# A change to a kernel

A Trainium2 kernel in raw Bass. Each change is traced through the code before it is run; then its result is given, and at the end why.

## The inputs

From the reference program:

~~~python
kernel_name = 'mk_recurrent_d4_jaxref_r8_28fdd6'
~~~

The reference program's inputs, by name, type and shape:

~~~text
L0_attn_x: float32 [4, 512, 128]
L0_attn_W_in: float32 [384, 128]
L0_attn_conv_w: float32 [192, 4]
L0_attn_conv_b: float32 [192]
L0_attn_W_gates: float32 [384, 192]
L0_attn_b_gates: float32 [384]
L0_attn_forget_base: float32 [192]
L0_attn_W_out: float32 [128, 192]
L0_ffn_weight: float32 [128, 128]
L0_ffn_disha: float32 [64, 128]
L1_attn_ln1_w: float32 [2, 128]
L1_attn_ln2_w: float32 [2, 128]
L1_attn_x_maa: float32 [2, 128]
L1_attn_w_maa: float32 [2, 128]
L1_attn_k_maa: float32 [2, 128]
L1_attn_v_maa: float32 [2, 128]
L1_attn_r_maa: float32 [2, 128]
L1_attn_g_maa: float32 [2, 128]
L1_attn_tm_w1: float32 [2, 128, 160]
L1_attn_tm_w2: float32 [2, 5, 32, 128]
L1_attn_td_w1: float32 [2, 128, 64]
L1_attn_td_w2: float32 [2, 64, 128]
L1_attn_time_decay: float32 [2, 2, 64]
L1_attn_time_first: float32 [2, 2, 64]
L1_attn_Wr: float32 [2, 128, 128]
L1_attn_Wk: float32 [2, 128, 128]
L1_attn_Wv: float32 [2, 128, 128]
L1_attn_Wo: float32 [2, 128, 128]
L1_attn_Wg: float32 [2, 128, 128]
L1_attn_gn_w: float32 [2, 128]
L1_attn_gn_b: float32 [2, 128]
L1_attn_ck_maa: float32 [2, 128]
L1_attn_cr_maa: float32 [2, 128]
L1_attn_cWk: float32 [2, 128, 384]
L1_attn_cWv: float32 [2, 384, 128]
L1_attn_cWr: float32 [2, 128, 128]
L1_attn_ln_out_w: float32 [128]
L1_ffn_Wqkv: float32 [6, 128, 3072]
L1_ffn_q_scale: float32 [6, 64]
L1_ffn_k_scale: float32 [6, 64]
L1_ffn_Wo: float32 [6, 1024, 128]
L1_ffn_ln_g: float32 [6, 128]
L1_ffn_ln_b: float32 [6, 128]
L1_ffn_W1: float32 [6, 128, 682]
L1_ffn_b1: float32 [6, 682]
L1_ffn_W2: float32 [6, 341, 128]
L1_ffn_b2: float32 [6, 128]
L2_attn_Wq: float32 [128, 128]
L2_attn_bq: float32 [128]
L2_attn_Wk: float32 [128, 128]
L2_attn_bk: float32 [128]
L2_attn_Wv: float32 [128, 128]
L2_attn_bv: float32 [128]
L2_attn_Wo: float32 [128, 128]
L2_attn_bo: float32 [128]
L2_ffn_gate_weight: float32 [16, 128]
L2_ffn_e_bias: float32 [16]
L2_ffn_gate_proj: float32 [16, 64, 128]
L2_ffn_up_proj: float32 [16, 64, 128]
L2_ffn_down_proj: float32 [16, 128, 64]
L3_attn_Wkqv: float32 [4, 128, 384]
L3_attn_Wm1: float32 [4, 128, 256]
L3_attn_bm1: float32 [4, 256]
L3_attn_Wm2: float32 [4, 128, 128]
L3_attn_bm2: float32 [4, 128]
L3_attn_gn_g: float32 [4, 128]
L3_attn_gn_b: float32 [4, 128]
L3_attn_Wf1: float32 [4, 128, 256]
L3_attn_bf1: float32 [4, 256]
L3_attn_Wf2: float32 [4, 256, 128]
L3_attn_bf2: float32 [4, 128]
L3_attn_ln_g: float32 [4, 128]
L3_attn_ln_b: float32 [4, 128]
L3_ffn_router_prob: float32 [4, 256, 4]
L3_ffn_norm_w: float32 [128]
L3_ffn_norm_b: float32 [128]
L3_ffn_q_w: float32 [128, 128]
L3_ffn_q_b: float32 [128]
L3_ffn_k_w: float32 [128, 128]
L3_ffn_k_b: float32 [128]
L3_ffn_v_w: float32 [128, 128]
L3_ffn_v_b: float32 [128]
L3_ffn_o_w: float32 [128, 128]
L3_ffn_o_b: float32 [128]
~~~

## The kernel

This version passes the check below. Parts that the changes do not touch are left out, as marked.

~~~python
from contextlib import ExitStack, contextmanager
import numpy as np
import concourse.bass as bass
from concourse import mybir
F32 = mybir.dt.float32
ALU = mybir.AluOpType
ACT = mybir.ActivationFunctionType
AX = mybir.AxisListType
P = 128
BATCH = 4
SEQ = 512
TOK = BATCH * SEQ
NSLAB = 20
LN_EPS = 1e-5
def offsets(parts):
    at, where = 0, {}
    for name, width in parts:
        where[name] = (at, width)
        at += width
    return where, at
CONST_PARTS = [("mean", P), ("ident", P), ("halves", P), ("mean_halves", P), ("tiny", 4), ("ones_row", P)]
# ... lines 22 to 41 left out
    def __init__(self, engine, sem, base=0, passed=None):
        self.engine, self.sem, self.base, self.n, self.passed = engine, sem, base, 0, passed
# ... lines 44 to 51 left out
def cols(b):
    return slice(b * SEQ, (b + 1) * SEQ)
RSQRT_SEED = 0x5F3759DF
def inverse_root(step, v, value, shifted, grown, root, done):
    whole = mybir.dt.int32
    step(v.tensor_scalar(shifted.bitcast(whole), value.bitcast(whole), 1, None, ALU.logical_shift_right))
    step(v.tensor_scalar(root.bitcast(whole), shifted.bitcast(whole), -1.0, float(RSQRT_SEED), ALU.mult, ALU.add))
# ... lines 59 to 65 left out
def layer_norm(nc, m, src, dst, gamma=None, beta=None, tag="ln", groups=1):
    ps, cen, sq = m.psum, m.slab(NSLAB - 1), m.slab(NSLAB - 2)
# ... lines 68 to 71 left out
    with phase(nc, f"{tag}_mean {tag}_centred {tag}_squared {tag}_var {tag}_own {tag}_root {tag}_spread {tag}_normed") as (
# ... lines 73 to 75 left out
        def part(h, i):
            return stats[h][:, 2 * n * i:2 * n * i + 2 * n]
        @block.tensor
        def _(pe):
            for b in range(BATCH):
                nc.tensor.matmul(ps[:, b, :], mean, src[:, cols(b)], start=True, stop=True).then_inc(mean_ready, 1)
            for b in range(BATCH):
                pe.wait_ge(squared, b + 1)
                for t in range(4):
                    at = slice(b * SEQ + t * P, b * SEQ + t * P + P)
                    last = nc.tensor.matmul(ps[:, 4 + b, groups * t:groups * t + groups], sq[:, at], average, start=True, stop=True)
                last.then_inc(var_ready, 1)
            for b in range(BATCH):
                pe.wait_ge(root_ready, b // 2 + 1)
                for t in range(4):
                    for g in range(groups):
                        c, wide = n * (b % 2) + groups * t + g, P // groups
                        root = part(b // 2, 3)[:, c:c + 1].broadcast_to([P, wide])
# ... lines 94 to 105 left out
        def _(dve):
            step = Chain(dve, own)
            def roots(h):
                dve.wait_ge(var_ready, 2 * h + 2)
                value, shifted, grown, root = (part(h, i) for i in range(4))
                step(nc.vector.tensor_scalar(value.rearrange("p (b t) -> p b t", b=2), variance(h), LN_EPS, None, ALU.add))
                inverse_root(step, nc.vector, value, shifted, grown, root, root_ready)
# ... lines 113 to 120 left out
            for b in range(BATCH):
                dve.wait_ge(mean_ready, b + 1)
                nc.vector.tensor_tensor(cen[:, cols(b)], src[:, cols(b)], ps[:, b, :], ALU.subtract).then_inc(centred, 1)
# ... lines 124 to 128 left out
def spread_norm(nc, m, src, dst, gamma=None, beta=None, tag="ln", mean=None, refine=True):
    ps, cen, sq, step = m.psum, m.slab(NSLAB - 1), m.slab(NSLAB - 2), m.slab(NSLAB - 3)
    mean = m.mean if mean is None else mean
    with phase(nc, f"{tag}_mean {tag}_centred {tag}_squared {tag}_var {tag}_std {tag}_own {tag}_normed") as (
            block, mean_ready, centred, squared, var_ready, std_ready, own, normed):
        @block.tensor
        def _(pe):
            for b in range(BATCH):
                nc.tensor.matmul(ps[:, b, :], mean, src[:, cols(b)], start=True, stop=True).then_inc(mean_ready, 1)
# ... lines 138 to 153 left out
        def _(dve):
            link = Chain(dve, own)
            for b in range(BATCH):
                dve.wait_ge(mean_ready, b + 1)
                nc.vector.tensor_tensor(cen[:, cols(b)], src[:, cols(b)], ps[:, b, :], ALU.subtract).then_inc(centred, 1)
# ... lines 159 to 186 left out
class Memory:
    def __init__(self, nc, ctx):
        self.nc = nc
        self.slabs = ctx.enter_context(nc.sbuf_tensor("slabs", [P, NSLAB * TOK], F32))
        where, width = offsets(CONST_PARTS)
        self.const = ctx.enter_context(nc.sbuf_tensor("constants", [P, width], F32))
        self.psum = ctx.enter_context(nc.psum_tensor("psum", [P, 8, 512], F32))
        self.masks = ctx.enter_context(nc.sbuf_tensor("window_masks", [P, 320], F32))[:, :]
        self.weights = ctx.enter_context(nc.sbuf_tensor("weights", [P, 5632], F32))
        def constant(name, rows=P):
            at, n = where[name]
# ... lines 198 to 201 left out
    def slab(self, i, n=1):
        return self.slabs[:, i * TOK:(i + n) * TOK]
def load(nc, pairs, tag):
    with phase(nc, f"{tag}_loaded") as (block, loaded):
        @block.sync
        def _(sp):
            for dst, src in pairs:
                sp.dma_start(dst, src).then_inc(loaded, 16)
            sp.wait_ge(loaded, 16 * len(pairs))
def block0(nc, m, ins, x):
    where, width = offsets(L0_PARTS)
    W = m.weights
    load(nc, [(W[:, 0:width], ins["L0"])], "l0")
    def w(name, a=0, n=None, rows=P):
        o, width = where[name]
# ... lines 217 to 219 left out
    ps = m.psum
# ... lines 221 to 355 left out
                nc.tensor.matmul(ps[:, b, :], w("w_out0", rows=HC), gate[0:HC, 0, cols(b)], start=True, stop=False)
                nc.tensor.matmul(ps[:, b, :], w("w_out1", rows=HC), gate[0:HC, 1, cols(b)],
                                 start=False, stop=True).then_inc(out_product, 1)
        @block.vector
        def _(dve):
            link = Chain(dve, out_step)
            for b in range(BATCH):
                dve.wait_ge(out_product, b + 1)
                link(nc.vector.scalar_tensor_tensor(out=ffn[:, cols(b)], in0=ffn[:, cols(b)], scalar=0.5, in1=ps[:, b, :],
                                                    op0=ALU.mult, op1=ALU.mult))
                link(nc.vector.tensor_tensor(x[:, cols(b)], x[:, cols(b)], ffn[:, cols(b)], ALU.add))
HEADS1, HD1 = 16, 64
PADSEQ = SEQ + 1
FF1 = 341
F1_PARTS = [("q", HEADS1 * HD1), ("k", HEADS1 * HD1), ("v", HEADS1 * HD1), ("out", HEADS1 * HD1), ("up", 6 * P), ("down", 3 * P),
            ("scales", 4 * HD1), ("ln_g", 1), ("ln_b", 1), ("b_up", 6), ("b_down", 1)]
FF1_ROWS = [P, P, FF1 - 2 * P]
REACH = 32
MASKED = -2.0 ** 120
WINDOW = 64
KEYS = WINDOW + REACH
STRIP = REACH + SEQ
HALF = HEADS1 // 2
PAIRS = HALF // 2
UNITS = 2 * (TOK // P)
GROUPED = 2 * PAIRS
def local_transformer(nc, m, ins, xn, g_out):
    where, width = offsets(F1_PARTS)
    W = m.slab(2, 3)[:, 0:width]
# ... lines 385 to 391 stand in the diff
        o, width = where[name]
        return W[0:rows, o + a:o + (a + n if n else width)]
    with phase(nc, "tables_loaded residual_padded") as (block, tables_loaded, residual_padded):
        @block.sync
        def _(sp):
            sp.dma_start(m.slab(5)[:, 0:1024], ins["rotary"]).then_inc(tables_loaded, 16)
            sp.dma_start(m.masks[:, 0:2 * KEYS], ins["masks"]).then_inc(tables_loaded, 16)
            sp.wait_ge(tables_loaded, 32)
        @block.vector
        def _(dve):
            nc.vector.memset(hA[:, :, 0:1], 0.0)
            nc.vector.memset(hB[:, :, 0:1], 0.0)
            nc.vector.tensor_copy(hA[:, :, 1:PADSEQ], xn.rearrange("p (b t) -> p b t", b=BATCH))
# ... lines 405 to 411 stand in the diff
            @block.sync
            def _(sp):
                sp.dma_start(W, ins["F1"][bass.ds(layer, 1)].rearrange("l p n -> (l p) n")).then_inc(layer_loaded, 16)
            @block.vector
            def _(dve):
                dve.wait_ge(layer_loaded, 16)
# ... lines 418 to 424 stand in the diff
    with phase(nc, "silu_done") as (block, silu_done):
# ... lines 426 to 439 stand in the diff
    sums = small[:, 0:16]
    logs, grown, root = (small[:, 16 + 16 * i:32 + 16 * i] for i in range(3))
    tops, denom, inverse, shifts = (small[:, 80 + 8 * i:88 + 8 * i] for i in range(4))
    v = [m.slab(16 + n // 2)[0:KEYS, 1024 * (n % 2):1024 * (n % 2) + 1024].rearrange("p (k d) -> p k d", k=2) for n in range(4)]
    tile_v = [m.slab(19)[:, 512 * n:512 * n + 512] for n in range(4)]
    contextT = [m.slab(18)[:, 1024 * n:1024 * n + 1024].rearrange("p (c k q) -> p c k q", c=2 * PAIRS, k=2) for n in range(2)]
# ... lines 446 to 455 stand in the diff
    def place(u):
        tile, half = u // 2, u % 2
        return tile // 4, tile % 4, half
    def moves(u):
        return 16 * sum(2 if place(n)[1] == 0 else 3 for n in range(u % 4, u + 1, 4))
    with phase(nc, "strip_ready qk_product qT_product kT_product v_product score_product pT_product pv_product out_product "
                   "squared logged rooted kT_copied qT_copied v_copied exp_done pT_copied context_copied "
                   "root_step unit_normed k_roped q_roped masked_step shift_ready inverted resid_done "
                   "rope_done probs_ready padded moved0 moved1 moved2 moved3") as (
            block, strip_ready, qk_product, qT_product, kT_product, v_product, score_product, pT_product, pv_product, out_product,
            squared, logged, rooted, kT_copied, qT_copied, v_copied, exp_done, pT_copied, context_copied,
            root_step, unit_normed, k_roped, q_roped, masked_step, shift_ready, inverted, resid_done,
            rope_done, probs_ready, padded, *moved):
        @block.sync
        def _(sp):
            for u in range(UNITS):
                b, t, half = place(u)
                sp.wait_ge(v_copied, u + 1)
                if u >= 4:
                    sp.wait_ge(pv_product, u - 3)
                sp.dma_start(v[u % 4][:, 1, :], tile_v[u % 4][REACH:P, :]).then_inc(moved[u % 4], 16)
                sp.dma_start(v[u % 4][REACH:KEYS, 0, :], tile_v[u % 4][0:WINDOW, :]).then_inc(moved[u % 4], 16)
                if t:
                    sp.dma_start(v[u % 4][0:REACH, 0, :], tile_v[(u - 2) % 4][P - REACH:P, :]).then_inc(moved[u % 4], 16)
            for n in range(4):
                sp.wait_ge(moved[n], moves(UNITS - 4 + n))
        @block.tensor
        def _(pe):
            def project(u):
                b, t, half = place(u)
                pe.wait_ge(strip_ready, 2 * b + 2)
                if u >= 1:
                    pe.wait_ge(unit_normed, u)
                tokens = shifted[:, b, REACH + t * P:REACH + t * P + P]
                for i, name in enumerate(("q", "k")):
                    last = nc.tensor.matmul(ps[:, i, :], tokens, w(name, 512 * half, 512), start=True, stop=True)
                last.then_inc(qk_product, 1)
            def turn_queries(u):
                pe.wait_ge(q_roped, u + 1)
                if u >= 1:
                    pe.wait_ge(kT_copied, u)
                for c in range(PAIRS):
                    last = nc.tensor.transpose(ps[:, 6, c * P:c * P + P], roped[:, 2 * c:2 * c + 2, :], m.ident)
# ... lines 499 to 505 stand in the diff
            def values(u):
                b, t, half = place(u)
                if u >= 1:
                    pe.wait_ge(v_copied, u)
                if u >= 4:
                    pe.wait_ge(resid_done, (u - 2) // 2)
                tokens = shifted[:, b, REACH + t * P:REACH + t * P + P]
                nc.tensor.matmul(V, tokens, w("v", 512 * half, 512), start=True, stop=True).then_inc(v_product, 1)
# ... lines 514 to 526 stand in the diff
                if u >= 1 or part:
                    pe.wait_ge(pT_copied, 2 * u + part)
                for n in range(4):
                    last = nc.tensor.transpose(ps[0:KEYS, 7, n * P:n * P + P], probs[:, 4 * part + n, :], m.ident)
                last.then_inc(pT_product, 1)
            def weigh(u):
                pe.wait_ge(pT_copied, 2 * u + 2)
                pe.wait_ge(moved[u % 4], moves(u))
                if u >= 1:
                    pe.wait_ge(context_copied, u)
                for n in range(GROUPED):
                    c, k = n // 2, n % 2
# ... lines 539 to 545 stand in the diff
                pe.wait_ge(context_copied, u + 1)
                pe.wait_ge(v_copied, min(u + 3, UNITS))
                if tile >= 1:
                    pe.wait_ge(resid_done, tile)
                for c in range(2 * PAIRS):
                    last = nc.tensor.matmul(OUT, w("out", c * P, P), contextT[tile % 2][:, c, :, :], start=(c == 0), stop=(c == 2 * PAIRS - 1))
                last.then_inc(out_product, 1)
            for i in range(UNITS + 7):
                if i < UNITS:
                    project(i)
                if 0 <= i - 5 < UNITS:
                    weigh(i - 5)
                if 0 <= i - 4 < UNITS:
                    turn_probs(i - 4, 0)
                if 0 <= i - 2 < UNITS:
                    turn_keys(i - 2)
                if 0 <= i - 6 < UNITS and i % 2 == 1:
                    project_out(i - 6)
                if 0 <= i - 4 < UNITS:
                    turn_probs(i - 4, 1)
                if 0 <= i - 3 < UNITS:
                    values(i - 3)
                if 0 <= i - 2 < UNITS:
                    score(i - 2)
                if 0 <= i - 1 < UNITS:
                    turn_queries(i - 1)
        @block.scalar
        def _(act):
            def square(u):
                act.wait_ge(qk_product, u + 1)
                if u >= 1:
                    act.wait_ge(root_step, ROOT_STEPS * (u - 1) + 1)
                nc.scalar.activation(squares, QK, ACT.Square).then_inc(squared, 1)
            def root_of_sum(u):
                act.wait_ge(root_step, ROOT_STEPS * u + 2)
                nc.scalar.activation(logs, sums, ACT.Ln, scale=LIFT).then_inc(logged, 1)
                act.wait_ge(logged, u + 1)
                nc.scalar.activation(root, logs, ACT.Exp, scale=-0.5).then_inc(rooted, 1)
            def copy_context(u):
                tile, half = u // 2, u % 2
                act.wait_ge(pv_product, u + 1)
                if tile >= 2 and half == 0:
                    act.wait_ge(out_product, tile - 1)
                out = contextT[tile % 2][:, PAIRS * half:PAIRS * half + PAIRS, :, :]
                nc.scalar.activation(out, CT.rearrange("p (c k q) -> p c k q", c=PAIRS, k=2), ACT.Copy).then_inc(context_copied, 1)
            def copy_keys(u):
                b, t, half = place(u)
                act.wait_ge(kT_product, u + 1)
                nc.scalar.activation(kT[:, PAIRS * half:PAIRS * half + PAIRS, REACH + t * P:REACH + t * P + P], KT, ACT.Copy).then_inc(kT_copied, 1)
            def copy_queries(u):
# ... lines 596 to 604 stand in the diff
                    act.wait_ge(moved[u % 4], moves(u - 4))
                    act.wait_ge(moved[(u - 2) % 4], moves(u - 2))
                nc.scalar.activation(tile_v[u % 4], V, ACT.Copy).then_inc(v_copied, 1)
            def copy_probs(u, part):
# ... lines 609 to 615 stand in the diff
                    act.wait_ge(pT_product, 2 * u)
                for n in range(GROUPED):
                    last = nc.scalar.activation(probs[:, n, :], masked[:, n, :], ACT.Exp, bias=shifts[:, n:n + 1], scale=8.0,
                                                accum_out=denom[:, n:n + 1])
                last.then_inc(exp_done, 1)
            nc.scalar.preload_act_table_set("natural_log_exp_and_others")
            for i in range(UNITS + 6):
                if i < UNITS:
                    square(i)
                if 0 <= i - 5 < UNITS:
                    copy_context(i - 5)
                if 0 <= i - 4 < UNITS:
                    copy_probs(i - 4, 0)
                if 0 <= i - 2 < UNITS:
                    copy_keys(i - 2)
                if i < UNITS:
                    root_of_sum(i)
                if 0 <= i - 3 < UNITS:
                    exponential(i - 3)
                if 0 <= i - 4 < UNITS:
                    copy_probs(i - 4, 1)
                if 0 <= i - 3 < UNITS:
                    copy_values(i - 3)
                if 0 <= i - 1 < UNITS:
                    copy_queries(i - 1)
        @block.vector
        def _(dve):
            def fill_strip(b):
                for half, start in ((slice(0, 64), 1), (slice(64, P), 0)):
                    nc.vector.tensor_copy(shifted[half, b, REACH:STRIP], hA[half, b, start:start + SEQ]).then_inc(strip_ready, 1)
# ... lines 646 to 650 left out
            def residual(u):
                b, t, half = place(u)
                dve.wait_ge(out_product, u // 2 + 1)
                at = slice(t * P + 1, t * P + 1 + P)
                nc.vector.tensor_tensor(hB[:, b, at], hA[:, b, at], OUT, ALU.add).then_inc(resid_done, 1)
            def sum_squares(u):
                step = Chain(dve, root_step, ROOT_STEPS * u)
                dve.wait_ge(squared, u + 1)
                step(nc.vector.tensor_reduce(sums, squares, axis=AX.X, op=ALU.add))
                nc.vector.tensor_scalar(sums, sums, 1e-24, None, ALU.max).then_inc(root_step, 1)
            def normalise(u):
                step = Chain(dve, root_step, ROOT_STEPS * u + 2)
                dve.wait_ge(rooted, u + 1)
                step(nc.vector.tensor_tensor(grown, root, sums, ALU.mult))
                step(nc.vector.scalar_tensor_tensor(out=grown, in0=grown, scalar=-0.5 * LIFT, in1=root, op0=ALU.mult, op1=ALU.mult))
                step(nc.vector.scalar_tensor_tensor(out=root, in0=grown, scalar=1.5, in1=root, op0=ALU.add, op1=ALU.mult))
                if u >= 1:
                    dve.wait_ge(rope_done, 4 * u)
                scale = root.rearrange("p (h o) -> p h o", o=1).broadcast_to([P, 16, HD1])
                nc.vector.tensor_tensor(normed, QK, scale, ALU.mult).then_inc(unit_normed, 1)
            def rope(u, side, done):
                dve.wait_ge(rope_done, 4 * u + 2 * side + 2)
                if u >= 1:
                    dve.wait_ge(kT_product if side else qT_product, u)
                at = slice(8 * side, 8 * side + 8)
                swapped = sines[:, at, :].rearrange("p h (s i) -> p h s i", s=2)[:, :, ::-1, :]
                nc.vector.tensor_tensor(roped[:, at, :].rearrange("p h (s i) -> p h s i", s=2),
                                        cosines[:, at, :].rearrange("p h (s i) -> p h s i", s=2), swapped, ALU.add).then_inc(done, 1)
            def mask_scores(u):
                b, t, half = place(u)
# ... lines 681 to 695 stand in the diff
                dve.wait_ge(masked_step, MAX_STEPS * u + 2)
                nc.vector.tensor_scalar(shifts, tops, -8.0, None, ALU.mult).then_inc(shift_ready, 1)
            for b in range(BATCH):
                fill_strip(b)
            nc.vector.memset(kT[:, :, 0:REACH], 0.0).then_inc(padded, 1)
            for i in range(UNITS + 7):
                if 0 <= i - 4 < UNITS:
                    total(i - 4)
                if 0 <= i - 2 < UNITS:
                    rope(i - 2, 1, k_roped)
                if 0 <= i - 3 < UNITS:
                    mask_scores(i - 3)
                if i < UNITS:
                    sum_squares(i)
                if 0 <= i - 6 < UNITS and i % 2 == 1:
                    residual(i - 6)
                if 0 <= i - 1 < UNITS:
                    rope(i - 1, 0, q_roped)
                if i < UNITS:
                    normalise(i)
        @block.gpsimd
        def _(pool):
            def finish_probs(u):
                pool.wait_ge(inverted, u + 1)
                scale = inverse.rearrange("p (n o) -> p n o", o=1).broadcast_to([P, GROUPED, KEYS])
                nc.gpsimd.tensor_tensor(probs, probs, scale, ALU.mult).then_inc(probs_ready, 1)
            def rope(u):
                b, t, half = place(u)
                pool.wait_ge(unit_normed, u + 1)
                for side in range(2):
                    at = slice(8 * side, 8 * side + 8)
                    if u >= 1:
                        pool.wait_ge(q_roped if side == 0 else k_roped, u)
                    for k, out in ((0, cosines), (1, sines)):
                        table = tables[:, t, 2 * side + k:2 * side + k + 1, :].broadcast_to([P, 8, HD1])
# ... lines 731 to 736 left out
def shift_tokens(nc, src, dst):
    with phase(nc, "shifted") as (block, shifted):
        @block.vector
        def _(dve):
            for half, start in ((slice(0, 64), 1), (slice(64, P), 0)):
                nc.vector.tensor_copy(dst[half, :].rearrange("p (b t) -> p b t", b=BATCH), src[half, :, start:start + SEQ])
def gated_feed_forward(nc, m, w, x, resid, out):
    ps = m.psum
# ... lines 745 to 796 left out
R_PARTS = [("tm_w1", 5 * MIX), ("tm_w2", P), ("tm_w2_last", P), ("td_w1", DECAY), ("td_w2", P), ("Wr", P), ("Wk", P),
# ... lines 798 to 802 left out
def recurrent_network(nc, m, ins, xn, s_out):
    where, width = offsets(R_PARTS)
# ... lines 805 to 807 left out
    def w(name, a=0, n=None, rows=slice(0, P)):
        o, width = where[name]
# ... lines 810 to 838 left out
def token_mix(nc, m, w, y, sx, mixes, mix_last, outs):
    ps = m.psum
# ... lines 841 to 865 left out
    with phase(nc, "shift_product scaled mixed_ready projected done low_product low_done decay_product decay_exp decay_tanh decay_step") as (
# ... lines 867 to 869 left out
        def _(pe):
            def project(n):
# ... lines 872 to 878 left out
                elif f == 2:
                    for t in range(SEQ // P):
                        at = slice(b * SEQ + t * P, b * SEQ + t * P + P)
# ... lines 882 to 887 left out
            for n, (f, b) in enumerate(units):
                if n >= 4:
                    pe.wait_ge(scaled, n - 3)
                rows = slice(MIX * f, MIX * f + MIX) if f < 4 else slice(0, MIX)
                weight = w("tm_w2" if f < 4 else "tm_w2_last", rows=rows)
                src = (mixes if f < 4 else mix_last)[rows, cols(b)]
                nc.tensor.matmul(ps[:, n % 4, :], weight, src, start=True, stop=True).then_inc(shift_product, 1)
# ... lines 895 to 898 left out
            for b in range(BATCH):
                pe.wait_ge(done, 20)
                nc.tensor.matmul(ps[:, b, :], w("td_w2", rows=slice(0, DECAY)), low[0:DECAY, cols(b)],
# ... lines 902 to 934 left out
        def _(act):
            for n, (f, b) in enumerate(units):
                act.wait_ge(projected, n + 1)
                func = [ACT.Tanh, ACT.Copy, ACT.Copy, ACT.Tanh, ACT.Tanh][f]
                rows = DECAY if f == 0 else P
                dst = [low, k, v, r, gate][f]
                if f == 1:
                    nc.scalar.activation(bonus[:, cols(b)], ps[:, 4 + n % 4, :], ACT.Copy, scale=w("time_first"))
# ... lines 943 to 953 left out
def pairwise_scan(nc, m, w, decay, k, bonus, v, r, out):
    ps = m.psum
    tiles = SEQ // P
# ... lines 957 to 960 left out
    at = 0
# ... lines 962 to 968 left out
    def blocks(a, size, b):
        per = a.shape[-1] // BATCH
        return a[:, b * per:b * per + per].rearrange("p (n s m) -> p n s m", s=2, m=size)
    with phase(nc, "whole_step pair_product masked placed r_decayed k_decayed cleared keysT_product keysT_copied "
                   "fed_product state_step out_product") as (
            block, whole_step, pair_product, masked, placed, r_decayed, k_decayed, cleared, keysT_product, keysT_copied,
            fed_product, state_step, out_product):
        @block.tensor
        def _(pe):
            for n, (level, b) in enumerate(jobs):
# ... lines 979 to 981 left out
                if 3 <= n < by_vector + 3:
                    pe.wait_ge(masked, n - 2)
# ... lines 984 to 986 left out
                for t in range(tiles):
                    tokens = slice(b * SEQ + t * P, b * SEQ + t * P + P)
                    for h in range(2):
                        rows = slice(64 * h, 64 * h + 64)
# ... lines 991 to 1005 left out
            for b in range(BATCH):
                pe.wait_ge(r_decayed, BATCH * (updates - 1) + b + 1)
                for t in range(tiles):
                    tokens = slice(b * SEQ + t * P, b * SEQ + t * P + P)
                    if t:
                        pe.wait_ge(state_step, 2 * BATCH * (t - 1) + 2 * b + 2)
                    for h in range(2):
                        rows, own = slice(64 * h, 64 * h + 64), slice(b * SEQ + t * P + 64 * h, b * SEQ + t * P + 64 * h + 64)
# ... lines 1014 to 1020 left out
        def _(dve):
# ... lines 1022 to 1025 left out
            for n, (level, b) in enumerate(jobs):
                dve.wait_ge(pair_product, n + 1)
                seen = ps[:, 2 * (n % 3):2 * (n % 3) + 2, :].rearrange("p h (t i) -> p (h t) i", i=P)
                size = LEVELS[level]
                if level == 0:
                    diagonal = m.ident.rearrange("p (o i) -> p o i", o=1).broadcast_to([P, 2 * tiles, P])
                    nc.vector.tensor_tensor(pairs[b], seen, diagonal, ALU.mult).then_inc(masked, 1)
                    continue
                if n < by_vector:
                    mask = masks[size].bitcast(mybir.dt.int32).rearrange("p (o i) -> p o i", o=1).broadcast_to([P, 2 * tiles, P])
                    dve.wait_ge(masked, n - BATCH + 1)
                    nc.vector.copy_predicated(pairs[b], mask, seen).then_inc(masked, 1)
# ... lines 1038 to 1042 left out
                nc.vector.tensor_tensor(late, late, before.broadcast_to(late.shape), ALU.mult).then_inc(r_decayed, 1)
            for t in range(tiles - 1):
                for b in range(BATCH):
                    dve.wait_ge(fed_product, b + 1)
                    dve.wait_ge(cleared, 1)
                    for h in range(2):
                        rows, own = slice(64 * h, 64 * h + 64), slice(t * P + 64 * h, t * P + 64 * h + 64)
# ... lines 1050 to 1058 left out
        def _(pool):
            nc.gpsimd.memset(m.slab(7), 0.0).then_inc(cleared, 1)
            for n, (level, b) in enumerate(jobs):
# ... lines 1062 to 1070 left out
                nc.gpsimd.tensor_tensor(early, early, behind.broadcast_to(early.shape), ALU.mult).then_inc(k_decayed, 1)
        @block.scalar
        def _(act):
            for n, (level, b) in enumerate(jobs):
# ... lines 1075 to 1078 left out
                act.wait_ge(masked, by_vector - BATCH + b + 1)
                for at in range(0, P, 2 * size):
                    seen = ps[at:at + size, 2 * (n % 3):2 * (n % 3) + 2, :].rearrange("p h (t i) -> p (h t) i", i=P)
                    last = nc.scalar.activation(pairs[b][at:at + size, :, at + size:at + 2 * size], seen[:, :, at + size:at + 2 * size], ACT.Copy)
                last.then_inc(placed, 1)
            for b in range(BATCH):
                act.wait_ge(keysT_product, b + 1)
                nc.scalar.activation(keysT[:, b, 0:tiles - 1, :], ps[:, b, 0:(tiles - 1) * P].rearrange("p (t d) -> p t d", d=P),
                                     ACT.Copy).then_inc(keysT_copied, 1)
            for b in range(BATCH):
                act.wait_ge(out_product, b + 1)
                nc.scalar.activation(out[:, cols(b)], ps[:, b, :], ACT.Copy)
def time_mix_output(nc, m, w, out, gate, h):
    ps = m.psum
# ... lines 1093 to 1109 left out
    ps = m.psum
# ... lines 1111 to 1174 left out
def full_attention(nc, m, xn, out, w, heads, scale, top, key_slab, query_slab, mask=None):
    ps = m.psum
# ... lines 1177 to 1181 left out
    keys = m.slab(key_slab, groups).rearrange("p (g t) -> p g t", g=groups)
# ... lines 1183 to 1194 left out
    first = [sum(len(quad) for quad in quads[:g]) for g in range(Q + 1)]
    def number(g, j):
        return first[g] + j
    def until(g, j):
        return min(first[g] + j + 1, first[g + 1]) if g >= 0 else 0
    def pair(p):
        return [(p // 2, j) for j in range(2 * (p % 2), min(2 * (p % 2) + 2, len(quads[p // 2])))] if 0 <= p < 2 * Q else []
    with phase(nc, "projected key_copied query_copied value_copied cleared") as (
            block, projected, key_copied, query_copied, value_copied, cleared):
        @block.tensor
        def _(pe):
# ... lines 1206 to 1210 left out
            for b in range(BATCH):
                if b >= 2:
                    pe.wait_ge(value_copied, b - 1)
                for t in range(4):
                    at = slice(t * P, t * P + P)
# ... lines 1216 to 1219 left out
        def _(act):
            for n in range(groups * BATCH):
                act.wait_ge(projected, 2 * n + 1)
                nc.scalar.activation(keys[:, n // BATCH, cols(n % BATCH)], ps[:, 2 * n % 6, :], ACT.Identity,
# ... lines 1224 to 1238 left out
    with phase(nc, "score_product scores_copied picked0 picked1 picked2 picked3 negmax_ready exp_done kept_ready probs_ready "
                   "pT_product pT_copied pv_done ctx_copied den_product inverted expanded spread_product normed_ready "
                   "out_product out_done") as (
            block, score_product, scores_copied, picked0, picked1, picked2, picked3, negmax_ready, exp_done, kept_ready, probs_ready,
            pT_product, pT_copied, pv_done, ctx_copied, den_product, inverted, expanded, spread_product, normed_ready,
# ... lines 1244 to 1250 left out
        def _(pe):
            def score(g):
                for j, (b, t, h, i) in enumerate(quads[g]):
                    pe.wait_ge(scores_copied, until(g - 1, j))
                    rows = slice(32 * (h % 4), 32 * (h % 4) + dh)
                    nc.tensor.matmul(ps[:, j, :], q[rows, h // 4, b * SEQ + t * P:b * SEQ + t * P + P], keys[rows, h // 4, cols(b)],
                                     start=True, stop=True).then_inc(score_product, 1)
            def turn(g, j):
                n = number(g, j)
                pe.wait_ge(finished, n + 1)
                if n >= 2:
                    pe.wait_ge(pT_copied, n - 1)
# ... lines 1263 to 1265 left out
            def weigh(g):
                pe.wait_ge(pT_copied, first[g + 1])
                if g >= 4 and g % 4 == 0:
                    pe.wait_ge(ctx_copied, g // 4)
                at = slice(P * (g % 4), P * (g % 4) + P)
# ... lines 1271 to 1299 left out
            nc.tensor.matmul(ps[:, 6, :], spread[:, 0, :], keys[:, 0, 0:SEQ], start=True, stop=True)
# ... lines 1301 to 1314 left out
        def _(act):
# ... lines 1316 to 1320 left out
            def copy_turned(g, j):
# ... lines 1322 to 1325 left out
                nc.scalar.activation(probsT[4 * (g % 2) + j], ps[:, 4 + n % 2, :].rearrange("p (k q) -> p k q", k=4),
                                     ACT.Copy).then_inc(pT_copied, 1)
            def copy_scores(g, j):
# ... lines 1329 to 1333 left out
                nc.scalar.activation(scores[4 * (g % 2) + j], ps[:, j, :], ACT.Copy).then_inc(scores_copied, 1)
            def copy_context(s):
# ... lines 1336 to 1338 left out
                nc.scalar.activation(ctx, ps[:, 6, :].rearrange("p (c q) -> p c q", c=4), ACT.Copy).then_inc(ctx_copied, 1)
            def expand(s):
# ... lines 1341 to 1344 left out
                nc.scalar.activation(own, inverse.rearrange("p (n o) -> p n o", o=1).broadcast_to([P, present, dh]),
                                     ACT.Copy).then_inc(expanded, 1)
# ... lines 1347 to 1358 left out
        def _(dve):
# ... lines 1360 to 1371 left out
            def finish(s):
# ... lines 1373 to 1375 left out
                else:
                    nc.vector.scalar_tensor_tensor(out=out[:, cols(s)], in0=ps[:, 7, :], scalar=w["bo"], in1=mask,
                                                   op0=ALU.add, op1=ALU.mult).then_inc(out_done, 1)
            def pick(p):
# ... lines 1380 to 1382 left out
                for k in range(passes):
                    for side in range(len(own)):
# ... lines 1385 to 1389 left out
                        else:
                            nc.vector.match_replace(out=work[side], in_to_replace=eight, in_values=scores[slot + side] if k == 1 else work[side],
                                                    imm_value=MASKED).then_inc(picked[b], 1)
# ... lines 1393 to 1416 left out
EXPERTS, GROUPS, PICKED_GROUPS, PICKED = 16, 4, 2, 4
M_PARTS = [("router", EXPERTS), ("gate", 8 * P), ("up", 8 * P), ("down", 8 * P), ("rows", 8 * P), ("e_bias", TOK // P * EXPERTS)]
def experts(nc, m, w, xn, g_out):
    ps = m.psum
    tiles, n = TOK // P, TOK // P * EXPERTS
# ... lines 1422 to 1427 left out
    with phase(nc, "logits_ready sig_ready route_step turned combineT_done") as (
            block, logits_ready, sig_ready, route_step, turned, combineT_done):
        @block.tensor
        def _(pe):
# ... lines 1432 to 1435 left out
            pe.wait_ge(turned, 1)
            for t in range(tiles):
                last = nc.tensor.transpose(ps[0:EXPERTS, 4 + t // 4, (t % 4) * P:(t % 4) * P + P], choice[:, t, :], m.ident)
            last.then_inc(turned, 1)
        @block.scalar
        def _(act):
# ... lines 1442 to 1445 left out
            act.wait_ge(turned, 2)
            for b in range(BATCH):
                nc.scalar.activation(combineT[0:EXPERTS, cols(b)], ps[0:EXPERTS, 4 + b, :], ACT.Copy)
        @block.vector
        def _(dve):
# ... lines 1451 to 1468 left out
            mask = gcmp.rearrange("p t (g o) -> p t g o", o=1).broadcast_to([P, tiles, GROUPS, 4])
            link(v.tensor_tensor(other.rearrange("p t (g k) -> p t g k", k=4), c4, mask, ALU.mult))
# ... lines 1471 to 1477 left out
            link(v.tensor_tensor(choice, sc, denom.rearrange("p (t o) -> p t o", o=1).broadcast_to([P, tiles, EXPERTS]), ALU.mult))
            v.memset(area[:, 1700:1701], 0.0).then_inc(turned, 1)
# ... lines 1480 to 1498 left out
                nc.tensor.matmul(ps[:, bank + 2, :], w("rows", c * P, P)[0:EXPERTS, :], combineT[0:EXPERTS, cols(b)],
                                 start=True, stop=True).then_inc(expert_product, 1)
# ... lines 1501 to 1524 left out
def rank_before(link, v, rank, value, cmp, n):
    for d in range(1, n):
        lo, hi = slice(0, n - d), slice(d, n)
# ... lines 1528 to 1531 left out
def columns_of(W, parts):
    where, _ = offsets(parts)
    def w(name, a=0, n=None, rows=slice(0, P)):
        o, width = where[name]
        return W[rows, o + a:o + (a + n if n else width)]
    return w
def block2(nc, m, ins, x):
# ... lines 1539 to 1544 left out
    weights = {"q": lambda c: wa("q2", c * P, P), "k": lambda c: wa("k2", c * P, P), "v": wa("v2"), "o": lambda c: wa("o2", c * P, P), "pick": wa("pick2"),
               "v_row": wa("v_row2", rows=slice(0, 1)), "bq": lambda c: wa("bq2", c, 1), "bk": lambda c: wa("bk2", c, 1),
# ... lines 1547 to 1578 left out
def retention(nc, m, w, falloff, h, r, batch):
    ps = m.psum
# ... lines 1581 to 1584 left out
    sums = m.slab(7)[:, 512:544]
    with phase(nc, "h_staged qk_product qk_done v_product v_done score_product decayed denom_ready divided "
                   "turned turned_copied r_product r_copied denom_step") as (
            block, h_staged, qk_product, qk_done, v_product, v_done, score_product, decayed, denom_ready, divided,
            turned, turned_copied, r_product, r_copied, denom_step):
        @block.tensor
        def _(pe):
# ... lines 1592 to 1602 left out
            for t in range(4):
# ... lines 1604 to 1606 left out
                last.then_inc(turned, 1)
# ... lines 1608 to 1612 left out
        def copy_turned(act, t):
            act.wait_ge(turned, t + 1)
            nc.scalar.activation(keptT[t][:, 0:t + 1, :], ps[:, t, 0:(t + 1) * P].rearrange("p (k q) -> p k q", q=P),
                                 ACT.Copy).then_inc(turned_copied, 1)
        @block.scalar
        def _(act):
            nc.scalar.activation(hb, h[:, bass.ds(batch * SEQ, SEQ)], ACT.Copy).then_inc(h_staged, 1)
            for i, dst in enumerate((k, q)):
                act.wait_ge(qk_product, i + 1)
                nc.scalar.activation(dst, ps[:, i, :], ACT.Copy).then_inc(qk_done, 1)
            act.wait_ge(v_product, 1)
            nc.scalar.activation(v, ps[:, 2, :].rearrange("p (t d) -> p t d", t=4), ACT.Copy).then_inc(v_done, 1)
            for t in range(4):
                n = (t + 1) * P
                act.wait_ge(denom_ready, t + 1)
                nc.scalar.activation(kept[t][:, 0:n], kept[t][:, 0:n], ACT.Copy, scale=sums[:, 8 * t + 2:8 * t + 3]).then_inc(divided, 1)
# ... lines 1629 to 1648 left out
    ps = m.psum
# ... lines 1650 to 1729 left out
def nested_attention(nc, m, ins, xn, g_out):
# ... lines 1731 to 1740 left out
    weights = {"q": lambda c: w("q3", c * P, P), "k": lambda c: w("k3", c * P, P), "v": w("v3"), "o": lambda c: w("o3", c * P, P), "pick": w("pick3"),
               "v_row": w("v_row3", rows=slice(0, 1)), "bq": lambda c: w("bq3", c, 1), "bk": lambda c: w("bk3", c, 1),
               "bo": w("bo3")}
    full_attention(nc, m, normed, g_out, weights, 8, P ** -0.5, False, 6, 8, mask=nested)
# ... lines 1745 to 1780 left out
def pack(parts, arrays):
    where, width = offsets(parts)
    out = np.zeros((P, width), np.float32)
    for name, a in arrays.items():
        at, w = where[name]
        assert a.shape[1] == w, (name, a.shape, w)
        out[:a.shape[0], at:at + w] = a
    return out
def chunk_cols(v, n):
    return v.reshape(n, -1).T
def constants():
    block = np.kron(np.eye(2), np.ones((64, 64)))
    tiny = np.zeros((P, 4))
    tiny[:, 0] = LN_EPS
    tiny[:, 1] = 1e-6
    return pack(CONST_PARTS, {
        "mean": np.full((P, P), 1.0 / P), "ident": np.eye(P), "halves": block, "mean_halves": block / 64, "tiny": tiny, "ones_row": np.ones((1, P))})
def rotary_tables():
    f = np.float32
    half = np.arange(0, HD1, 2, dtype=f)
    inv_freq = (f(1.0) / f(10000.0) ** (half / f(HD1))).astype(f)
    t = np.arange(SEQ, dtype=f)
    freqs = np.concatenate([t[:, None] * inv_freq[None, :]] * 2, -1)
    base = (half + f(0.4 * HD1)) / f(1.4 * HD1)
    scale = base[None, :] ** ((t - SEQ // 2) / f(REACH // 2))[:, None]
    scale = np.concatenate([scale, scale], -1).astype(f)
    sign = np.where(np.arange(HD1) < HD1 // 2, f(1), f(-1))
    inv = f(1.0) / scale
    cos, sin = np.cos(freqs), np.sin(freqs) * sign
    kinds = np.stack([a.astype(f) for a in (cos * scale, sin * scale, cos * inv, sin * inv)], 1)
    return f(1024) * kinds.reshape(4, P, 4, HD1).transpose(1, 0, 2, 3).reshape(P, -1)
# ... lines 1812 to 1818 stand in the diff
    inner = HEADS1 * HD1
    wq, wk, wv = (i["L1_ffn_Wqkv"][n][:, c * inner:(c + 1) * inner] for c in range(3))
    qs, ks = i["L1_ffn_q_scale"][n], i["L1_ffn_k_scale"][n]
    up = i["L1_ffn_W1"][n]
    b_up = i["L1_ffn_b1"][n]
    chunks = [slice(h * FF1 + c * P, h * FF1 + min((c + 1) * P, FF1)) for h in range(2) for c in range(3)]
    return pack(F1_PARTS, {
        "q": wq, "k": wk, "v": wv, "out": i["L1_ffn_Wo"][n].reshape(8, P, P).transpose(1, 0, 2).reshape(P, -1),
        "up": np.concatenate([pad_cols(up[:, c], P) for c in chunks], 1),
        "down": np.concatenate([np.pad(i["L1_ffn_W2"][n][c], ((0, P - (c.stop - c.start)), (0, 0))) for c in chunks[:3]], 1),
        "scales": np.tile(np.concatenate([qs, qs, ks, ks])[None], (P, 1)),
        "ln_g": i["L1_ffn_ln_g"][n][:, None], "ln_b": i["L1_ffn_ln_b"][n][:, None],
        "b_up": np.stack([np.pad(b_up[c], (0, P - (c.stop - c.start))) for c in chunks], 1),
        "b_down": i["L1_ffn_b2"][n][:, None]})
def level_masks():
    j, i = np.arange(P)[:, None], np.arange(P)[None, :]
    return np.concatenate([(j // (2 * n) == i // (2 * n)) & (j // n % 2 == 0) & (i // n % 2 == 1) for n in MASKED_LEVELS],
                          axis=1).astype(np.float32)
def recurrent_layer(i, n):
    a = {name: i[f"L1_attn_{name}"][n] for name in (
        "tm_w1", "td_w1", "td_w2", "Wr", "Wk", "Wv", "Wg", "Wo", "cWk", "cWr")}
    for name in ("ln1_w", "ln2_w", "x_maa", "w_maa", "k_maa", "v_maa", "r_maa", "g_maa", "gn_w", "gn_b", "ck_maa", "cr_maa"):
        a[name] = i[f"L1_attn_{name}"][n][:, None]
    for name in ("time_decay", "time_first"):
        a[name] = i[f"L1_attn_{name}"][n].reshape(P, 1)
    tm = i["L1_attn_tm_w2"][n]
    a["tm_w2"], a["tm_w2_last"] = tm[:4].reshape(4 * MIX, P), tm[4]
    a["cWv"] = i["L1_attn_cWv"][n].reshape(3, P, P).transpose(1, 0, 2).reshape(P, -1)
    a["ln_out_w"] = i["L1_attn_ln_out_w"][:, None]
    return pack(R_PARTS, a)
def spread_heads(a, heads):
    out = np.zeros((a.shape[0], heads, 32), a.dtype)
    out[:, :, :P // heads] = a.reshape(-1, heads, P // heads)
    return out.reshape(a.shape[0], -1)
def spread_rows(a, heads):
    return spread_heads(a.T, heads).T.reshape(heads // 4, P, P).transpose(1, 0, 2).reshape(P, -1)
def nested_rows(a):
    rows = spread_rows(a, 8)
    last = np.zeros((P, P), a.dtype)
    last[64:96] = rows[0:32, 0:P]
    return np.concatenate([rows, last], axis=1)
def pick_sums(row):
    out = np.zeros((P, 4), np.float32)
    out[np.arange(4) * 32 + row, np.arange(4)] = 1.0
# ... lines 1863 to 1871 left out
    rows = np.kron(np.eye(EXPERTS), np.ones((1, 64)))
# ... lines 1873 to 1876 left out
def retention_falloff():
    q, k = np.arange(SEQ)[:, None], np.arange(SEQ)[None, :]
    a = (q >= k) / (1.0 + np.sqrt(q)) / np.sqrt(P)
    return a.reshape(4, P, SEQ).transpose(1, 0, 2).reshape(P, -1).astype(np.float32)
# ... lines 1881 to 1888 left out
def nested_mask():
    return (np.arange(P)[:, None] < (P >> (np.arange(SEQ) // P))[None, :]).astype(np.float32)
# ... lines 1891 to 1897 left out
def lay_out(i):
    h = HID
    arrays = {"x": i["L0_attn_x"].reshape(TOK, P).T, "const": constants()}
    conv_w = np.concatenate([i["L0_attn_conv_w"][:HC], i["L0_attn_conv_w"][HC:]], axis=1)
    arrays["L0"] = pack(L0_PARTS, {
# ... lines 1903 to 1905 left out
        "ffn": i["L0_ffn_weight"].T, "disha": np.concatenate([i["L0_ffn_disha"]] * 2),
# ... lines 1907 to 1917 left out
def kernel(**inputs):
# ... lines 1919 to 1922 left out
    ins = {k: nc.dram_tensor(k, v.shape, F32, kind="ExternalInput").ap() for k, v in arrays.items()}
# ... lines 1924 to 1927 left out
~~~

## The check

Each version is built for the chip and then run in the instruction-level simulator with its race detector on. The run must end, and the outputs must be finite and agree with the reference within bounds. A version can fail by a data race, a semaphore race, a deadlock, NaN or inf, wrong values, a read of memory that it has not written, or a refusal by the build. The simulator fills memory that was never written with NaN and refuses most reads of bytes that still belong to an earlier tile.

## Change 1, to the kernel above

~~~diff
--- before.py
+++ after.py
@@ -385,7 +385,7 @@
     angles = m.slab(5)[:, 0:1024].rearrange("p (t k d) -> p t k d", t=4, k=4)
     tables = m.slab(5)[:, 1024:2048].rearrange("p (t k d) -> p t k d", t=4, k=4)
     shifted = m.slab(6, 2)[:, 0:BATCH * STRIP].rearrange("p (b t) -> p b t", b=BATCH)
-    qBD = m.slab(7)[:, 256:1280].rearrange("p (n w h q) -> p n w h q", n=PAIRS, w=2, h=2)
+    qT = m.slab(7)[:, 256:768].rearrange("p (n q) -> p n q", n=PAIRS)
     hA = m.slab(8, 2)[:, 0:BATCH * PADSEQ].rearrange("p (b t) -> p b t", b=BATCH)
     hB = m.slab(10, 2)[:, 0:BATCH * PADSEQ].rearrange("p (b t) -> p b t", b=BATCH)
     def w(name, a=0, n=None, rows=P):
@@ -405,7 +405,6 @@
         @block.gpsimd
         def _(pool):
             nc.gpsimd.memset(shifted[:, :, 0:REACH], 0.0)
-            nc.gpsimd.memset(m.slab(7)[:, 256:1280], 0.0)
             nc.gpsimd.memset(m.slab(16, 2), 0.0)
     with nc.Fori(0, 6) as layer:
         with phase(nc, "layer_loaded tables_scaled") as (block, layer_loaded, tables_scaled):
@@ -418,7 +417,7 @@
                 scale = w("scales").rearrange("p (o n) -> p o n", o=1).broadcast_to([P, 4, 4 * HD1])
                 nc.vector.tensor_tensor(tables.rearrange("p t k d -> p t (k d)"), angles.rearrange("p t k d -> p t (k d)"),
                                         scale, ALU.mult)
-        windowed_attention(nc, m, w, tables, shifted, qBD, hA, hB)
+        windowed_attention(nc, m, w, tables, shifted, qT, hA, hB)
         shift_tokens(nc, hB, m.slab(12))
         layer_norm(nc, m, m.slab(12), m.slab(13), w("ln_g"), w("ln_b"), tag="f1")
         gated_feed_forward(nc, m, w, m.slab(13), hB, hA)
@@ -426,14 +425,14 @@
         @block.scalar
         def _(act):
             nc.scalar.activation(g_out.rearrange("p (b t) -> p b t", b=BATCH), hA[:, :, 1:PADSEQ], ACT.Silu)
-def windowed_attention(nc, m, w, tables, shifted, qBD, hA, hB):
+def windowed_attention(nc, m, w, tables, shifted, qT, hA, hB):
     ps = m.psum
     squares = m.slab(12)[:, 0:1024].rearrange("p (h d) -> p h d", d=HD1)
     normed = m.slab(12)[:, 1024:2048].rearrange("p (h d) -> p h d", d=HD1)
     cosines = m.slab(13)[:, 0:1024].rearrange("p (h d) -> p h d", d=HD1)
     sines = m.slab(13)[:, 1024:2048].rearrange("p (h d) -> p h d", d=HD1)
     roped = m.slab(14)[:, 0:1024].rearrange("p (h d) -> p h d", d=HD1)
-    turned = m.slab(14)[:, 1024:2048].rearrange("p (n k q) -> p n k q", n=PAIRS, k=2)
+    turned = m.slab(14)[:, 1024:2048].rearrange("p (n q) -> p n q", n=GROUPED)
     masked = m.slab(15)[:, 0:GROUPED * KEYS].rearrange("p (n k) -> p n k", n=GROUPED)
     probs = m.slab(15)[:, 1024:1024 + GROUPED * KEYS].rearrange("p (n k) -> p n k", n=GROUPED)
     small = m.slab(15)[:, 1800:1992]
@@ -446,10 +445,10 @@
     kT = m.weights[:, 0:2 * PAIRS * STRIP].rearrange("p (c t) -> p c t", c=2 * PAIRS)
     mask = [m.masks[:, KEYS * n:KEYS * n + KEYS] for n in range(2)]
     QK = ps[:, 0:2, :].rearrange("p b (h d) -> p (b h) d", d=HD1)
-    QT = ps[:, 6, :].rearrange("p (n k q) -> p n k q", n=PAIRS, k=2)
+    QT = ps[:, 6, :].rearrange("p (n q) -> p n q", n=PAIRS)
     KT = ps[:, 6, :].rearrange("p (n t) -> p n t", n=PAIRS)
     SCORES = ps[:, 4:6, 0:4 * KEYS].rearrange("p b (n k) -> p b n k", n=4)
-    PT = ps[0:KEYS, 7, :].rearrange("p (n k q) -> p n k q", n=2, k=2)
+    PT = ps[0:KEYS, 7, :].rearrange("p (n q) -> p n q", n=4)
     V, CT, OUT = ps[:, 2, :], ps[:, 3, :], ps[:, 2, 0:P]
     ROOT_STEPS, MAX_STEPS = 5, 2
     LIFT = 2.0 ** 20
@@ -499,7 +498,7 @@
                 last.then_inc(qT_product, 1)
             def turn_keys(u):
                 pe.wait_ge(k_roped, u + 1)
-                pe.wait_ge(qT_copied, 2 * u + 2)
+                pe.wait_ge(qT_copied, u + 1)
                 for c in range(PAIRS):
                     last = nc.tensor.transpose(KT[:, c, :], roped[:, 8 + 2 * c:10 + 2 * c, :], m.ident)
                 last.then_inc(kT_product, 1)
@@ -514,13 +513,16 @@
             def score(u):
                 b, t, half = place(u)
                 pe.wait_ge(kT_copied, u + 1)
-                pe.wait_ge(qT_copied, 2 * u + 2)
+                pe.wait_ge(qT_copied, u + 1)
                 if u >= 1:
                     pe.wait_ge(masked_step, 2 * (u - 1) + 1)
                 for n in range(GROUPED):
-                    c, k = n // 2, n % 2
-                    keys = kT[:, PAIRS * half + c, t * P + k * WINDOW:t * P + k * WINDOW + KEYS]
-                    last = nc.tensor.matmul(SCORES[:, n // 4, n % 4, :], qBD[:, c, k, :, :], keys, start=True, stop=True)
+                    c, h = n // 2, n % 2
+                    for k in range(2):
+                        keys = kT[64 * h:64 * h + 64, PAIRS * half + c, t * P + k * WINDOW:t * P + k * WINDOW + KEYS]
+                        queries = qT[64 * h:64 * h + 64, c, k * WINDOW:k * WINDOW + WINDOW]
+                        last = nc.tensor.matmul(ps[k * WINDOW:k * WINDOW + WINDOW, 4 + h, KEYS * c:KEYS * c + KEYS], queries, keys,
+                                                start=True, stop=True)
                 last.then_inc(score_product, 1)
             def turn_probs(u, part):
                 pe.wait_ge(probs_ready, u + 1)
@@ -539,7 +541,7 @@
                     for h in range(2):
                         rows = slice(64 * h, 64 * h + 64)
                         last = nc.tensor.matmul(ps[rows, 3, WINDOW * n:WINDOW * n + WINDOW], v[u % 4][:, k, c * P + 64 * h:c * P + 64 * h + 64],
-                                                turned[0:KEYS, c, k, rows], start=True, stop=True)
+                                                turned[0:KEYS, PAIRS * h + c, k * WINDOW:k * WINDOW + WINDOW], start=True, stop=True)
                 last.then_inc(pv_product, 1)
             def project_out(u):
                 tile = u // 2
@@ -596,9 +598,7 @@
                 act.wait_ge(qT_product, u + 1)
                 if u >= 1:
                     act.wait_ge(score_product, u)
-                for h in range(2):
-                    rows = slice(64 * h, 64 * h + 64)
-                    nc.scalar.activation(qBD[rows, :, :, h, :], QT[rows, :, :, :], ACT.Copy).then_inc(qT_copied, 1)
+                nc.scalar.activation(qT, QT, ACT.Copy).then_inc(qT_copied, 1)
             def copy_values(u):
                 act.wait_ge(v_product, u + 1)
                 if u >= 4:
@@ -609,7 +609,7 @@
                 act.wait_ge(pT_product, 2 * u + part + 1)
                 if u >= 1:
                     act.wait_ge(pv_product, u)
-                nc.scalar.activation(turned[0:KEYS, 2 * part:2 * part + 2, :, :], PT, ACT.Copy).then_inc(pT_copied, 1)
+                nc.scalar.activation(turned[0:KEYS, 4 * part:4 * part + 4, :], PT, ACT.Copy).then_inc(pT_copied, 1)
             def exponential(u):
                 act.wait_ge(shift_ready, u + 1)
                 if u >= 1:
@@ -681,15 +681,8 @@
                 dve.wait_ge(score_product, u + 1)
                 if u >= 1:
                     dve.wait_ge(exp_done, u)
-                src = ps[:, 4:6, 0:4 * KEYS].rearrange("p b (n k j) -> p b n k j", n=2, k=2)
-                if t == 0:
-                    for k in range(2):
-                        shape = mask[k].rearrange("p (o r j) -> p o r j", o=1, r=1).broadcast_to([P, 2, 2, KEYS])
-                        last = nc.vector.tensor_tensor(masked.rearrange("p (b n k) j -> p b n k j", b=2, n=2)[:, :, :, k, :],
-                                                       src[:, :, :, k, :], shape, ALU.add)
-                else:
-                    shape = mask[1].rearrange("p (o r j) -> p o r j", o=1, r=1).broadcast_to([P, 2, 4, KEYS])
-                    last = nc.vector.tensor_tensor(masked.rearrange("p (b n) j -> p b n j", b=2), SCORES, shape, ALU.add)
+                shape = mask[1 if t else 0].rearrange("p (o r j) -> p o r j", o=1, r=1).broadcast_to([P, 2, 4, KEYS])
+                last = nc.vector.tensor_tensor(masked.rearrange("p (b n) j -> p b n j", b=2), SCORES, shape, ALU.add)
                 last.then_inc(masked_step, 1)
                 dve.wait_ge(masked_step, MAX_STEPS * u + 1)
                 nc.vector.tensor_reduce(tops, masked, axis=AX.X, op=ALU.max).then_inc(masked_step, 1)
@@ -1812,7 +1805,8 @@
 def window_masks():
     q, k = np.arange(P)[:, None] % WINDOW, np.arange(KEYS)[None, :]
     seen = (q <= k) & (k <= q + REACH)
-    return np.concatenate([np.where(s, 0, MASKED) for s in (seen & (k >= REACH), seen)], 1).astype(np.float32)
+    first = np.arange(P)[:, None] >= WINDOW
+    return np.concatenate([np.where(s, 0, MASKED) for s in (seen & ((k >= REACH) | first), seen)], 1).astype(np.float32)
 def pad_cols(a, n):
     return np.concatenate([a, np.zeros((a.shape[0], n - a.shape[1]), a.dtype)], 1)
 def local_layer(i, n):
~~~

### Trace

1. The diff, hunk by hunk.
 - 385: `qBD` (slab 7, columns 256:1280) becomes `qT` (256:768, four planes of 128).
 - 405: the Pool memset of slab 7, 256:1280, goes.
 - 418 and 426: the argument is renamed.
 - 426: `turned` becomes eight planes of 128 in slab 14, 1024:2048.
 - 446: `QT` (bank 6) and `PT` (bank 7) are viewed flat.
 - 499 and 514: the waits on `qT_copied` go from `2 * u + 2` to `u + 1`. `score` issues 16 matmuls into banks 4 and 5 instead of 8.
 - 539: `weigh` takes another plane of `turned`.
 - 596: two Act copies become one, with one increment.
 - 609: `copy_probs` writes planes 4*part to 4*part+3.
 - 681: the t == 0 branch of `mask_scores` goes.
 - 1812: the host builds the first mask by partition.

2. Hunk 385 and the removed memset. `shifted` takes 4 * 544 = 2176 columns from slab 6, ending at column 128 of slab 7, so `qT` at 256 is clear of it. Does anything still need the zeros? They filled the off-diagonal blocks of `qBD`. Now `nc.scalar.activation(qT, QT, ACT.Copy)` writes 128 partitions by 512 columns, which is all of `qT`. `score(u)` reads only `qT`, after `qT_copied >= u + 1`. The removed memset carried no increment, so no wait loses its source.

3. What `QT` holds. `turn_queries` transposes `roped[:, 2 * c:2 * c + 2, :]`, 128 tokens by (2 heads, 64), into `ps[:, 6, c * P:c * P + P]`. Partition 64h + d is therefore head 2c+h, and the free index is the token. `qT[64 * h:64 * h + 64, c, k * WINDOW:k * WINDOW + WINDOW]` is that head's window k. The copy has shape [128, 4, 128] on both sides, in fp32, and Act may read PSUM.

4. Counts on `qT_copied`. Each unit now adds 1.
 - u=0: one copy; `turn_keys(0)` and `score(0)` wait for 1.
 - u=1: both wait for 2.
 - u=31 (UNITS = 2 * 16 = 32): both wait for 32, which is the total.
 All increments come from Act, in order. Is a wait with the old scale left behind? `turn_queries` waits on `q_roped` and `kT_copied`, and `copy_queries` on `qT_product` and `score_product`. No other printed line names the semaphore. The bodies at 646-650 and 731-736 are left out; nothing printed ties them to it.

5. WAR on `qT` and on bank 6. `copy_queries(u)` waits `score_product >= u`, so `score(u-1)` has finished with `qT`. For u=1 it waits for 1, which comes from `score(0)`. On PE, trip i=2 issues `score(0)` and then `turn_queries(1)`; Act's copy at its trip 2 needs both. `score(0)` needs `kT_copied >= 1`, from `copy_keys(0)` earlier in Act's trip 2, and `qT_copied >= 1` from Act's trip 1. No cycle. Bank 6 passes to the keys after `qT_copied`, and back to the queries after `kT_copied >= u`.

6. The score matmuls. The stationary operand is [64, 64], the moving operand [64, 96]; both start at partition 64h. The output is `ps[k * WINDOW:k * WINDOW + WINDOW, 4 + h, KEYS * c:KEYS * c + KEYS]`. For n=0 (c=0, h=0), k=0 gives partitions 0:64 of bank 4, columns 0:96, and k=1 gives partitions 64:128. For n=1 (h=1) the same goes to bank 5. For n=7 (c=3, h=1) the columns are 288:384, inside the 512 of the bank. The array tiles (64h, 64k) start on multiples of 32 that match the operands.

7. Can two row tiles collide in a bank? The Trainium skill's PSUM page forbids different row tiles from accessing one bank at the same time, and allows different column tiles on disjoint partitions. Row tile h=0 writes only bank 4 and h=1 only bank 5; within a bank only the column tile varies. That closes the collision. The neighbours on PE, `values` (bank 2) before and `turn_queries` (bank 6) after, use other banks.

8. Does `start=True` sixteen times damage anything? Per that page it clears bits, not data, over the bank and the written quadrants. Partitions 0:64 and 64:128 are whole quadrants and no group accumulates, so all 32 column blocks keep their data. `last` is the k=1 matmul of n=7; the TensorE page has matmuls complete in program order, so one increment covers all sixteen. The overwrite is guarded by `masked_step >= 2 * (u - 1) + 1`, met by the add that reads the previous scores.

9. Ranges of `kT`. For t=0, k=0 the columns are 0:96, with 0:32 zeroed by `memset(kT[:, :, 0:REACH], 0.0)`. For k=1 they are 64:160; tile 0's keys lie at 32:160. For t=3, k=1 they are 448:544, the end of the strip. Partition halves of rows that are already fully written introduce no unwritten bytes. The query and key slices use the same h and c, so the product is the one formerly made by the block-diagonal operand.

10. Layout downstream. `SCORES` is (bank h, block c), so `masked` plane j = 4h + c, and the partition is 64k + q. Formerly plane 2c + k had partitions 64h + q. Maxima, shifts, exponentials, `denom` and `inverse` are per (partition, plane), so each still covers one row of 96 keys.

11. Masks. At t > 0 every row needs `seen`, with q = p % 64; `mask[1]` is that. At t=0 window 0 must also have key >= 32, and window 1 only `seen`. The new table gives `seen & ((k >= REACH) | first)` with `first` meaning p >= 64, which is window 1 in the new layout. The name reads backwards, but the condition is the needed one: p=10 is refused key 20, and p=74 keeps it when 10 <= 20 <= 42. The table stays [128, 192], as the DMA wants. Could a row be entirely masked? For p=0, key 32 satisfies 0 <= 32 <= 32, so no.

12. The single add in `mask_scores`. In `shape`, [P, 2, 4, 96] matches `SCORES` and the view of `masked`; one input is in PSUM, one in SBUF. `last.then_inc(masked_step, 1)` is once per unit, and the reduction waits for `MAX_STEPS * u + 1`. The removed branch also incremented once, so counts are unchanged. It had a first add without an increment; that is gone too.

13. Turning and weighing. `turn_probs(u, part)` transposes planes 4*part+n to bank 7, [96, 128] each; `copy_probs` stores them in the same planes of `turned`, 4 * 128 = 512 on both sides. `weigh` reads `PAIRS * h + c` = 4h + c, columns 64k:64k+64, for n = 2c + k: n=0, h=1 reads plane 4, n=7, h=1 reads plane 7, columns 64:128. The values are `v[u % 4][:, k, c * P + 64 * h:...]`, the same head and window. The contraction is 96 rows on both operands and the output is 64 by 64. `pe.wait_ge(pT_copied, 2 * u + 2)` covers both parts, needed because h=1 now comes from part 1; `pv_product >= u` guards the overwrite.

14. Output. Bank 3 stays (64h + d) by (c, k, q), which `copy_context` reads unchanged, so the projection weights still match.

15. Weighing up: no fault was found. The riskiest new access is the 64-row score matmul into banks shared by tiles; `ps[k * WINDOW:k * WINDOW + WINDOW, 4 + h, ...]` closes it by keeping each row tile in its own bank. The layout change is carried through mask, transpose and weighing consistently. The remaining doubt lies in the left-out bodies and the build's handling of 64 by 64 tiles. The forecast is a pass.

Verdict before the run: it passes the check (chance of passing: 91 in 100).

### Result

The version passed the check. It also gave the right result on a Trainium2 chip.

## Why change 1 passed

A near version failed with a data race:

~~~text
PsumBankConflict: PSUM bank conflict (core 0): PE WRITE(psum) and the earlier PE WRITE(psum) both use PSUM bank 4, partitions 0-31, and nothing orders them: the earlier instruction is PE instruction #123 and engine PE is only synchronized with PE instructions through #122. PSUM collision: two Tensor Engine matmuls from different row tiles (stationary operands at SBUF partitions 0 and 64, tiling mode 64x64) write the same PSUM bank quadrant (partitions 0-63 and 0-63) without ordering. The PE array runs different row tiles of one tiling mode concurrently; on trn2 this is NRT error 1004 (PSUM_COLLISION) at 4 or more fp32 columns per matmul and silently wrong sums at 1-2 columns.
[cut]
~~~

From that version to this one:

~~~diff
--- before.py
+++ after.py
@@ -522,5 +522,5 @@
                         keys = kT[64 * h:64 * h + 64, PAIRS * half + c, t * P + k * WINDOW:t * P + k * WINDOW + KEYS]
                         queries = qT[64 * h:64 * h + 64, c, k * WINDOW:k * WINDOW + WINDOW]
-                        last = nc.tensor.matmul(ps[k * WINDOW:k * WINDOW + WINDOW, 4 + n // 4, KEYS * (n % 4):KEYS * (n % 4) + KEYS], queries, keys,
+                        last = nc.tensor.matmul(ps[k * WINDOW:k * WINDOW + WINDOW, 4 + h, KEYS * c:KEYS * c + KEYS], queries, keys,
                                                 start=True, stop=True)
                 last.then_inc(score_product, 1)
@@ -542,5 +542,5 @@
                         rows = slice(64 * h, 64 * h + 64)
                         last = nc.tensor.matmul(ps[rows, 3, WINDOW * n:WINDOW * n + WINDOW], v[u % 4][:, k, c * P + 64 * h:c * P + 64 * h + 64],
-                                                turned[0:KEYS, 2 * c + h, k * WINDOW:k * WINDOW + WINDOW], start=True, stop=True)
+                                                turned[0:KEYS, PAIRS * h + c, k * WINDOW:k * WINDOW + WINDOW], start=True, stop=True)
                 last.then_inc(pv_product, 1)
             def project_out(u):
~~~

The likeliest break was the split of one full-height score matmul into 64-row ones. Heads `h = 0` and `h = 1` have stationary operands starting at partitions 0 and 64, so they are different row tiles. The skill's PSUM page lets different column tiles share a bank on disjoint partitions, but not different row tiles at the same time.

The line that keeps this right is the output `ps[k * WINDOW:k * WINDOW + WINDOW, 4 + h, KEYS * c:KEYS * c + KEYS]`. Row tile 0 writes only bank 4 and row tile 64 only bank 5. Within a bank, only `k` changes the column tile.

The near version used `4 + n // 4`. There n=0 (h=0) and n=1 (h=1) both wrote bank 4, at columns 0:96 and 96:192. For the same `k` they share quadrants, and disjoint columns do not help. The message reports this: stationary partitions 0 and 64, mode 64x64, output partitions 0-63 for both. The pair is likely n=0 and n=1 at `k = 0`; the message does not name loop indices.

Moving `h` into the bank changes a score's plane from `2 * c + h` to `4 * h + c`. `turned[0:KEYS, PAIRS * h + c, ...]` follows that, with `PAIRS` = 4, so each value matrix meets its own head's probabilities.

The trace in hindsight. The forecast was right. Step 7 decided it, on the rule of one row tile per bank; steps 10 and 13 carried the plane order through.

Step 8 is false at "all 32 column blocks": 8 values of `n` times 2 of `k` give 16 output blocks, four per bank and partition half. Its conclusion stands. Step 4 is false at "No other printed line names the semaphore": the phase string and its `as` tuple also name `qT_copied`, though no other printed line waits on it or increments it.

Steps 4 and 15 left unprinted bodies open. The passing run and the right result on the chip settle the doubt about 64 by 64 tiles and show no fault from those bodies.

To carry over. When a matmul is split into row tiles by the start partition of its operands, check that no two different row tiles of one tiling mode write the same PSUM bank and quadrant unordered, even at disjoint columns. If the bank index changes to ensure this, follow the new plane order to every reader.
